# A change to a kernel

A Trainium2 kernel in raw Bass. Each change is traced through the code before it is run; then its result is given, and at the end why.

## The inputs

From the reference program:

~~~python
kernel_name = 'mk_adaln_d1_jaxref_r8_b6ec93'
~~~

The reference program's inputs, by name, type and shape:

~~~text
L0_attn_x: float32 [1, 2048, 128]
L0_attn_Wq: float32 [128, 1024]
L0_attn_bq: float32 [1024]
L0_attn_Wk: float32 [128, 256]
L0_attn_bk: float32 [256]
L0_attn_Wv: float32 [128, 256]
L0_attn_bv: float32 [256]
L0_attn_Wo: float32 [1024, 128]
L0_attn_bo: float32 [128]
L0_ffn_gate: float32 [128, 8]
L0_ffn_experts_w1: float32 [8, 128, 512]
L0_ffn_experts_w2: float32 [8, 512, 128]
L0_ffn_experts_w3: float32 [8, 128, 512]
L0_c: float32 [1, 128]
L0_wmod: float32 [128, 768]
~~~

## The kernel

This version passes the check below. Parts that the changes do not touch are left out, as marked.

~~~python
from contextlib import ExitStack
import numpy as np
import concourse.bass as bass
from concourse import mybir
ALU = mybir.AluOpType
ACT = mybir.ActivationFunctionType
AX = mybir.AxisListType
F32 = mybir.dt.float32
F32R = mybir.dt.float32r
BF16 = mybir.dt.bfloat16
P = 128
BANK = 512
HEAD = 64
HALF = HEAD // 2
LN_EPS = 1e-5
GATE_FLOOR = 0.25
MASKED = -1e30
ROPE_BASE = 10000.0
def rotary_tables(tokens):
    inv_freq = (1.0 / np.float32(ROPE_BASE) ** (np.arange(0, HEAD, 2, dtype=np.float32) / np.float32(HEAD)))
    angle = np.arange(tokens, dtype=np.float32)[:, None] * inv_freq.astype(np.float32)[None, :]
    cos, sin = np.cos(angle).astype(np.float32), np.sin(angle).astype(np.float32)
    return cos, np.concatenate([-sin, sin], 1)
def constants(tokens, experts):
    cos, sin = rotary_tables(tokens)
    row, col = np.arange(P)[:, None], np.arange(P)[None, :]
    earlier = np.arange(experts)[None, :] < np.arange(experts)[:, None]
    return {
        "k_cos": cos,
        "k_sin": sin,
        "k_ident": np.eye(P, dtype=np.float32),
        "k_causal": np.stack([np.where(col <= row, 0.0, MASKED), np.where(row <= col, 0.0, MASKED)], 1)
        .astype(np.float32),
        "k_earlier": np.broadcast_to(earlier.astype(np.float32).reshape(1, -1), (P, experts * experts)).copy(),
    }
def block_kernel(nc, x_in, Wq, bq, Wk, bk, Wv, bv, Wo, bo, gate, w1, w2, w3, c, wmod,
                 cos, sin, ident_in, causal_in, earlier_in, out):
    T, E = x_in.shape[1], x_in.shape[2]
    GROUPS = Wk.shape[1] // HEAD
    QH = Wq.shape[1] // HEAD // GROUPS
    PAIRS = QH // 2
    TILES = T // P
    QK = (QH + 1) * HEAD
    QKV = QK + HEAD
    NX, INNER = w1.shape[0], w1.shape[2]
    IT = INNER // P
    TB = BANK // P
    SCORE_BANKS, RING_BANKS = 3, 3
    CHUNKS = TILES // TB
    SCALE = float(HEAD) ** -0.5
    assert E == P and SCALE == 0.125 and QH == 4
    PAIR_STEPS = range(CHUNKS * PAIRS)
    N_J = CHUNKS * PAIRS
    def weight(x):
        if x[0] in ("s", "max"):
            _, J, m, t, b = x if x[0] == "max" else (x[0], x[1], x[4], x[3], x[2])
            part = 1.0 if b < J % N_J // PAIRS else ((t + 1) if x[0] == "max" else (TB - t)) / TB
            return part * (2.8 if x[0] == "max" else 2.0)
        return {"pv": 2.1, "qmax": 2.0, "proj": 3.0, "low": 3.0, "qk": 3.5, "poolsum": 0.01, "maxed": 0.5, "diagsum": 3.3, "quadsum": 0.01, "sum": 2.8,
                "rowsum": 7.0, "norm": 2.8, "out": 8.0}[x[0]]
    def maxima(J, m):
        return [("max", J, m, t, b) for t in range(TB) for b in range(J % N_J // PAIRS + 1)] + [("maxed", J, m)]
    def max_steps(J):
        first, second = maxima(J, 0), maxima(J, 1)
        return first + second[:3] + [("qmax", J, 0)] + second[3:]
    def parts(ch):
        i = ch * TB
        return [("proj", i), ("proj", i + 1), ("low", i), ("proj", i + 2), ("low", i + 1), ("proj", i + 3),
                ("low", i + 2), ("low", i + 3)]
    def turned(ch):
        return [("qk", ch * TB + t) for t in range(TB)]
    def tail_steps(J):
        steps = [("sum", J, m, piece) for m in range(2) for piece in range(3)]
        steps += [("rowsum", J), ("norm", J)]
        return steps + ([("out", J // PAIRS)] if J % PAIRS == PAIRS - 1 else [])
    def diag_steps(J):
        if J // PAIRS == CHUNKS - 1:
            return [("diagsum", J, m, part) for m in range(2) for part in range(2)]
        return [("poolsum", J, m, J // PAIRS) for m in range(2)]
    main = []
    starts, pending = [], []
    for J in PAIR_STEPS:
# ... lines 83 to 93 left out
    before = np.cumsum([0.0] + [weight(x) for x in main])
    begin = [float(before[k]) for k in starts]
    begin.append(begin[-1] + 30.0)
    def place(items, lo, hi):
        at = [begin[int(x)] + (x % 1) * (begin[int(x) + 1] - begin[int(x)]) for x in (lo, hi)]
        ends = np.cumsum([weight(x) for x in items])
        return [(at[0] + (at[1] - at[0]) * float(end - weight(x) / 2) / float(ends[-1]), x)
                for x, end in zip(items, ends)]
    def merge(*placed):
        return [x for _, x in sorted((y for items in placed for y in items), key=lambda y: y[0])]
    end = N_J
    side = [
# ... lines 106 to 110 left out
        place(parts(CHUNKS), 6.2, 7.0), place(turned(CHUNKS), 7.3, 7.4), place(max_steps(end), 7.4, 7.7),
        place(parts(CHUNKS + 1), 7.4, 7.95), place(maxima(end + 1, 0) + maxima(end + 1, 1), 7.75, 7.99),
        place([("qmax", end, 1)], 7.75, 7.76),
        place(turned(CHUNKS + 1), 8.0, 8.4), place([("qmax", end + 1, m) for m in range(2)], 8.4, 8.7),
        place(diag_steps(5), 6.0, 6.1), place(tail_steps(5), 6.25, 6.47),
        place(diag_steps(6) + tail_steps(6), 7.0, 7.45),
        place(diag_steps(7) + tail_steps(7), 8.0, 8.9),
    ] + [place([("qmax", J, 1)], J - 0.02, J - 0.01) for J in range(2, N_J)]\
      + [place(diag_steps(J), J + 1.0, J + 1.1) for J in range(5)]\
      + [place(tail_steps(J), J + 1.35, J + 1.8) for J in range(5)]
    body = [("values",)] + merge([(float(b), x) for b, x in zip(before, main)], [(begin[end], x) for x in pending],
                                 *side)
    lead_in = parts(CHUNKS) + turned(CHUNKS) + merge(
        place(max_steps(end) + [("qmax", end, 1)] + max_steps(end + 1) + [("qmax", end + 1, 1)], 0.0, 1.0), place(parts(CHUNKS + 1), 0.0, 1.0)) + turned(CHUNKS + 1)
    class Counts:
        def __init__(self, order):
            self.order = order
# ... lines 128 to 137 left out
                    "max": [(x, "dve")], "qmax": [(x, "act")], "rowsum": [(x, "dve")],
                    "out": [(x, "dve")],
                }.get(x[0], []):
                    self.slot_at[key] = len(self.engine_of)
                    self.engine_of.append(engine)
            self.vector_links = sum((x[0] == "maxed" and x[1] % N_J >= PAIRS)
                                    + (x[0] == "sum" and x[1] >= PAIRS and x[3] == 1) + 2 * (x[0] == "rowsum")
                                    for x in order)
        def emptied(self, key):
            n = self.slot_at[key]
            return self.engine_of[n], self.engine_of[:n + 1].count(self.engine_of[n])
    QUADS = 7
    quad_of, quad_owner = {}, []
    for x in body:
        if x[0] == "s" and x[3] == 0:
            _, J, q, _, m = x
            if q < J // PAIRS or q == 0:
                quad_of[J, m, q] = len(quad_owner)
                quad_owner.append((J, m, q))
    with ExitStack() as ctx:
        def sb(name, shape, dt=F32):
            return ctx.enter_context(nc.sbuf_tensor(name, shape, dt))
        def sem(name):
            return ctx.enter_context(nc.semaphore(name))
        PS = ctx.enter_context(nc.psum_tensor("PS", [P, 8, BANK], F32))
        SCORES, RING, AV = 0, 3, 6
        ident = sb("ident", [P, P])
        ident16 = sb("ident16", [P, P], BF16)
        causal16 = sb("causal16", [P, 2, P], BF16)
        cos_sb = sb("cos_sb", [P, TILES, HALF])
        sin_sb = sb("sin_sb", [P, TILES, HEAD])
        wqkv = sb("wqkv", [P, GROUPS + 1, QKV])
        bqkv = sb("bqkv", [P, GROUPS + 1, QKV])
        wo_sb = sb("wo_sb", [P, GROUPS, PAIRS, E])
        c_sb = sb("c_sb", [P, 1])
        ones = sb("ones", [P, HEAD])
        gate_sb = sb("gate_sb", [P, NX])
        modcol = sb("modcol", [P, 4])
        gates = sb("gates", [P, 2, E])
        XA = sb("XA", [P, TILES, E])
# ... lines 178 to 188 left out
        QT = sb("QT", [P, 2, QH, BANK], F32R)
        QMT = sb("QMT", [P, QH, BANK], F32R)
        KT = sb("KT", [P, 2, T], F32R)
        V = sb("V", [P, TILES, HEAD])
# ... lines 193 to 197 left out
        attnT = sb("attnT", [P, PAIRS, BANK])
        full = sb("full", [P, QUADS, TB, BANK])
        diag = sb("diag", [P, 2, TB, BANK])
        X = full[:, 0].rearrange("p a b -> p (a b)").rearrange("p (i e) -> p i e", e=E)
# ... lines 202 to 210 left out
        w2_gated = weights[:, :, 3 * INNER:3 * INNER + IT * E].rearrange("p n (t e) -> p n t e", e=E)
        silu_g = full[:, 5, 0:2, :]
        rank_gt = full[:, 6].rearrange("p a b -> p (a b)")[:, 0:TILES * NX * NX]\
            .rearrange("p (t a b) -> p t a b", a=NX, b=NX)
        rank_eq = diag[:, 0].rearrange("p a b -> p (a b)")[:, 0:TILES * NX * NX]\
            .rearrange("p (t a b) -> p t a b", a=NX, b=NX)
        earlier = full[:, 5, 2, 0:NX * NX].rearrange("p (a b) -> p a b", b=NX)
        logits, rank, tok_w = (full[:, 5, 3, n * TILES * NX:(n + 1) * TILES * NX]
                               .rearrange("p (t x) -> p t x", x=NX) for n in range(3))
        best = sb("best", [P, TILES])
        tok_sum = sb("tok_sum", [P, TILES])
        tok_wT = sb("tok_wT", [P, NX, TILES])
        ld_x, ld_mod, ld_const, ld_attn, ld_router = (
# ... lines 224 to 231 left out
        ring_filled, ring_act, ring_dve, vector_chain = (
            sem("ring_filled"), sem("ring_act"), sem("ring_dve"), sem("vector_chain"))
        max_ready, scores_ready, probs_ready, pv_done = (
            sem("max_ready"), sem("scores_ready"), sem("probs_ready"), sem("pv_done"))
        diag_added, sum_ready, attn_ready = sem("diag_added"), sem("sum_ready"), sem("attn_ready")
# ... lines 237 to 248 left out
        POOL_OPS = 4
# ... lines 250 to 258 left out
                (max_ready, k.get("maxed", 0)), (scores_ready, k.get("s", 0)), (probs_ready, k.get("s", 0)),
                (pv_done, k.get("pv", 0)), (sum_ready, k.get("sum", 0) // 3),
                (attn_ready, k.get("norm", 0)), (values_ready, k.get("values", 0)),
                (parts_ready, k.get("low", 0)), (low_ready, k.get("low", 0)), (q_max_ready, k.get("low", 0)),
            ]
        ring_sem = {"act": ring_act, "dve": ring_dve}
        lead, loop = Counts(lead_in), Counts(body)
        UNITS = CHUNKS * IT
        @block.sync
        def _(sp):
            sp.dma_start(X[:], x_in[0].rearrange("(i p) e -> p i e", p=P)).then_inc(ld_x, 16)
            sp.dma_start(wmod_sb[:], wmod).then_inc(ld_mod, 16)
            sp.dma_start(c_sb[:], c.rearrange("a e -> e a")).then_inc(ld_mod, 16)
            sp.dma_start(ident[:], ident_in).then_inc(ld_const, 16)
            sp.dma_start(causal[:], causal_in).then_inc(ld_const, 16)
            sp.dma_start(bo_sb[:], bo.partition_broadcast(P)).then_inc(ld_const, 16)
            sp.dma_start(wo_sb[:], Wo.rearrange("(g j p) e -> p g j e", p=P, j=PAIRS)).then_inc(ld_const, 16)
            q_cols, k_cols = slice(0, QH * HEAD), slice(QH * HEAD, QK)
            for m, (w, b, at) in enumerate(((Wq, bq, q_cols), (Wk, bk, k_cols), (Wv, bv, slice(QK, QKV)))):
                w_g, b_g = w.rearrange("e (g n) -> e g n", g=GROUPS), b.rearrange("(g n) -> g n", g=GROUPS)
                for lo, n in ((0, GROUPS), (GROUPS, 1)):
                    sp.dma_start(wqkv[:, lo:lo + n, at], w_g[:, 0:n]).then_inc(ld_attn, 16)
                    sp.dma_start(bqkv[:, lo:lo + n, at], b_g[0:n].partition_broadcast(P)).then_inc(ld_attn, 16)
            sp.dma_start(cos_sb[:], cos.rearrange("(i p) d -> p i d", p=P)).then_inc(ld_attn, 16)
            sp.dma_start(sin_sb[:], sin.rearrange("(i p) d -> p i d", p=P)).then_inc(ld_attn, 16)
            sp.dma_start(gate_sb[:], gate).then_inc(ld_attn, 16)
            def load_expert(e, b):
                sp.dma_start(w1_sb[:, b, :], w1[bass.ds(e, 1)].rearrange("o h i -> h (o i)")).then_inc(ld_w[b], 16)
                sp.dma_start(w3_sb[:, b, :], w3[bass.ds(e, 1)].rearrange("o h i -> h (o i)")).then_inc(ld_w[b], 16)
                sp.dma_start(w2_sb[:, b, :, :], w2[bass.ds(e, 1)].rearrange("o (t p) h -> p (o t) h", p=P))\
                  .then_inc(ld_w[b], 16)
            def end_walk(n):
                for s, count in loop_sems(n):
                    if count:
                        sp.wait_ge(s, count)
                sp.wait_ge(engine_through, 4)
                for s, count in loop_sems(n):
                    if count:
                        sp.sem_clear(s)
                sp.sem_clear(engine_through)
                sp.sem_inc(group_go, 1)
            end_walk(lead)
            with sp.Fori(0, GROUPS) as g:
                end_walk(loop)
            sp.dma_start(full[:, 5, 2, 0:NX * NX], earlier_in).then_inc(ld_router, 16)
            for b in range(2):
                load_expert(b, b)
            with sp.Fori(0, NX // 2 - 1) as turn:
                e0 = turn * 2
                for b in range(2):
                    sp.wait_ge(y_filled, (e0 + b + 1) * CHUNKS)
                    load_expert(e0 + 2 + b, b)
            sp.wait_ge(y_added, NX * TILES)
            sp.dma_start(out[0].rearrange("(i p) e -> p i e", p=P), XA[:]).then_inc(stored, 16)
            sp.wait_ge(stored, 16)
        @block.gpsimd
        def _(pool):
            chain = [0]
            def link(ins):
                chain[0] += 1
                ins.then_inc(pool_chain, 1)
                return chain[0]
            def gate_w2(b):
                nc.gpsimd.tensor_tensor(w2_gated[:, b], w2_sb[:, b],
                                        gates[:, 1:2, :].broadcast_to([P, IT, E]), ALU.mult).then_inc(w2_ready, 1)
            nc.gpsimd.memset(ones[:], 1.0)
            nc.gpsimd.memset(k_split[:, :, 1, HEAD:HEAD + 1].bitcast(F32), 1.0)
            nc.gpsimd.memset(k_split[:, :, 1, HEAD + 1:P].bitcast(F32), 0.0)
            nc.gpsimd.memset(q_max[:, :, :, :, HEAD + 1:P].bitcast(F32), 0.0)
            for r in range(1, TB):
                last = nc.gpsimd.memset(diag[:, :, r, 0:r * P], 0.0)
            last.then_inc(pads_ready, 1)
            pool.wait_ge(ld_attn, 240)
            def walk(n, ends):
                chain[0] = 0
                for x in n.order:
                    if x[0] == "proj":
                        rotary(n, x)
                    elif x[0] == "poolsum":
                        _, J, m, q = x
                        ch = J // PAIRS
                        if q > 1:
                            pool.wait_ge(pool_added, n.at["poolsum", J, m, q - 1] + 1)
                        if q < ch:
                            pool.wait_ge(pv_done, n.at["pv", J, q, TB - 1] + 1)
                            a, b = quad_of[J, m, q] % QUADS, quad_of[J, m, q - 1] % QUADS
                            nc.gpsimd.tensor_tensor(full[:, a], full[:, a], full[:, b], ALU.add)\
                              .then_inc(pool_added, 1)
                            continue
                        pool.wait_ge(probs_ready, n.at["s", J, ch, TB - 1, m] + 1)
                        acc = full[:, quad_of[J, m, max(ch - 1, 0)] % QUADS]
                        if ch:
                            pool.wait_ge(pv_done, n.at["pv", J, ch - 1, TB - 1] + 1)
                            for r in range(TB):
                                last = nc.gpsimd.tensor_tensor(acc[:, r, r * P:BANK], acc[:, r, r * P:BANK],
                                                               diag[:, m, r, r * P:BANK], ALU.add)
                        else:
                            for r in range(0, TB, 2):
                                last = nc.gpsimd.tensor_tensor(acc[:, r // 2, r * P:BANK], diag[:, m, r, r * P:BANK],
                                                               diag[:, m, r + 1, r * P:BANK], ALU.add)
                        last.then_inc(pool_added, 1)
                pool.sem_inc(engine_through, 1)
                pool.wait_ge(group_go, ends)
# ... lines 362 to 386 left out
            def gate_w2(b):
                nc.gpsimd.tensor_tensor(w2_gated[:, b], w2_sb[:, b],
                                        gates[:, 1:2, :].broadcast_to([P, IT, E]), ALU.mult).then_inc(w2_ready, 1)
# ... lines 390 to 393 left out
            with pool.Fori(0, NX // 2 - 1) as turn:
                e0 = turn * 2
                for b in range(2):
                    pool.wait_ge(ld_w[b], e0 * 24 + 96)
                    pool.wait_ge(y_filled, (e0 + b + 1) * CHUNKS)
                    gate_w2(b)
        @block.scalar
        def _(act):
            act.wait_ge(ld_mod, 32)
            nc.scalar.activation(silu_c[:], c_sb[:, 0:1].broadcast_to([P, P]), ACT.Silu).then_inc(silu_c_ready, 1)
            def norm(k):
                act.wait_ge(var_ready, k + 1)
                nc.scalar.activation(rstd[:], moments[:, :, 1], ACT.Sqrt).then_inc(std_ready, 1)
                if k == 0:
                    act.wait_ge(mod_ready, 1)
                for r in range(CHUNKS):
                    act.wait_ge(norm_transposed, k * CHUNKS + r + 1)
                    nc.scalar.activation(hT[:, r * TB:(r + 1) * TB, :].rearrange("p a b -> p (a b)"), PS[:, r, :],
                                         ACT.Identity, bias=modcol[:, 2 * k:2 * k + 1],
                                         scale=modcol[:, 2 * k + 1:2 * k + 2]).then_inc(hT_ready, 1)
            norm(0)
            def ring_to(n, dst, key, width, shape=None):
                slot = n.slot_at[key]
                act.wait_ge(ring_filled, slot + 1)
                src = PS[:, RING + slot % RING_BANKS, 0:width]
                if shape:
                    src = src.rearrange("p (a b) -> p a b", a=shape)
                nc.scalar.activation(dst, src, ACT.Copy).then_inc(ring_act, 1)
            def exps(n, x):
                _, J, q, r, m = x
                ch = J // PAIRS
                bank = SCORES + n.at[x] % SCORE_BANKS
                if q < ch:
                    k = quad_of[J, m, q]
                    if r == 0 and k >= QUADS:
                        oJ, om, oq = quad_owner[k - QUADS]
                        if oq >= oJ // PAIRS - 1:
                            act.wait_ge(ring_filled, n.slot_at["rowsum", oJ] + 1)
                        else:
                            if ("poolsum", oJ, om, oq + 1) in n.at:
                                act.wait_ge(pool_added, n.at["poolsum", oJ, om, oq + 1] + 1)
                            else:
                                act.wait_ge(quad_added, n.at["quadsum", oJ, om, TB - 1] // TB + 1)
                    act.wait_ge(scores_ready, n.at[x] + 1)
                    nc.scalar.activation(full[:, k % QUADS, r, :], PS[:, bank, :], ACT.Exp).then_inc(probs_ready, 1)
                else:
                    if r == 0 and J > 0:
                        act.wait_ge(pv_done, n.at["pv", J - 1, (J - 1) // PAIRS, TB - 1] + 1)
                        if ("poolsum", J - 1, m, (J - 1) // PAIRS) in n.at:
                            act.wait_ge(pool_added, n.at["poolsum", J - 1, m, (J - 1) // PAIRS] + 1)
                        else:
                            act.wait_ge(diag_added, n.at["diagsum", J - 1, m, 1] // 2 + 1)
                    act.wait_ge(scores_ready, n.at[x] + 1)
                    nc.scalar.activation(diag[:, m, r, r * P:BANK], PS[:, bank, r * P:BANK], ACT.Exp)\
                      .then_inc(probs_ready, 1)
            def round_parts(n, x):
                b, ch = x[1] % TB, x[1] // TB
                act.wait_ge(rotated_ready, n.at[x] + 1)
                if ("k", x[1] - TB) in n.slot_at:
                    act.wait_ge(ring_filled, n.slot_at["k", x[1] - TB] + 1)
                q = rotated[:, b % 2, 0:QH * HEAD].rearrange("p (h n) -> p h n", n=HEAD)
                k = rotated[:, b % 2, QH * HEAD:QK].unsqueeze(1).broadcast_to([P, 2, HEAD])
                nc.scalar.copy(q_split[:, b, :, 0, :], q)
                nc.scalar.copy(k_split[:, b, 0, :].rearrange("p (a n) -> p a n", a=2), k).then_inc(parts_ready, 1)
                nc.scalar.copy(q_max[:, ch % 2, b, :, 0:HEAD], q).then_inc(q_max_ready, 1)
            def walk(n, ends):
                for x in n.order:
                    if x[0] == "low":
                        round_parts(n, x)
                    elif x[0] == "qk":
                        i = x[1] % TILES
                        ch, t = divmod(i, TB)
                        ring_to(n, QT[:, ch % 2, :, t * P:(t + 1) * P], ("q",) + x[1:], QH * P, QH)
                        ring_to(n, KT[:, :, i * P:(i + 1) * P], ("k",) + x[1:], 2 * P, 2)
                    elif x[0] == "qmax":
                        ring_to(n, QMT[:, 2 * (x[1] % PAIRS) + x[2], :], x, BANK)
                    elif x[0] == "s":
                        exps(n, x)
                    elif x[0] == "values":
                        nc.scalar.copy(V[:, 0:2 * TB, :], V_next[:]).then_inc(values_ready, 1)
                act.sem_inc(engine_through, 1)
                act.wait_ge(group_go, ends)
# ... lines 476 to 482 left out
            with act.Fori(0, NX // 2) as turn:
                e0 = turn * 2
                for u in range(2 * UNITS):
                    act.wait_ge(gu_filled, e0 * UNITS + u + 1)
                    nc.scalar.activation(silu_g[:, u % 2, :], PS[:, 2 * (u % 2), :], ACT.Silu).then_inc(silu_ready, 1)
        @block.vector
        def _(dve):
            chain = [0]
            def link(ins):
                chain[0] += 1
                ins.then_inc(dve_chain, 1)
                dve.wait_ge(dve_chain, chain[0])
            def norm(k, source):
                for i in range(TILES):
                    last = nc.vector.bn_stats(stats[:, i, :], source[:, i, :])
                link(last)
                for i in range(TILES):
                    last = nc.vector.bn_aggr(moments[:, i, :], stats[:, i, :])
                link(last)
                nc.vector.tensor_scalar(moments[:, :, 1], moments[:, :, 1], LN_EPS, None, ALU.add)\
                  .then_inc(var_ready, 1)
                dve.wait_ge(std_ready, k + 1)
                link(nc.vector.reciprocal(rstd[:], rstd[:]))
                for i in range(TILES):
                    last = nc.vector.tensor_scalar(X[:, i, :], source[:, i, :], moments[:, i, 0:1], rstd[:, i:i + 1],
                                                   ALU.subtract, ALU.mult)
                    if i % TB == TB - 1:
                        last.then_inc(norm_ready, 1)
# ... lines 511 to 515 left out
            nc.vector.tensor_scalar(gate_abs[:], gate_abs[:], GATE_FLOOR, None, ALU.max)
            nc.vector.tensor_scalar(gate_sign[:], ga_gb, 0.0, 2.0, ALU.is_ge, ALU.mult)
            nc.vector.tensor_copy(modcol[:, 0:4:2], PS[:, 6, 0:4:2])
            link(nc.vector.tensor_scalar(modcol[:, 1:4:2], PS[:, 6, 1:4:2], 1.0, None, ALU.add))
            link(nc.vector.scalar_tensor_tensor(out=gates[:], in0=gate_sign[:], scalar=-1.0, in1=gate_abs[:],
                                                op0=ALU.add, op1=ALU.mult))
            dve.wait_ge(ld_const, 64)
            nc.vector.tensor_copy(ident16[:], ident[:])
            nc.vector.tensor_copy(causal16[:], causal[:])
            link(nc.vector.tensor_tensor(gate_bo[:], gates[:, 0, :], bo_sb[:], ALU.mult))
            dve.wait_ge(ld_x, 16)
            nc.vector.tensor_tensor(XA[:], X[:], gate_bo[:].unsqueeze(1).broadcast_to([P, TILES, E]), ALU.add)
            for g in range(GROUPS):
                last = nc.vector.tensor_tensor(wo_sb[:, g], wo_sb[:, g],
                                               gates[:, 0:1, :].broadcast_to([P, PAIRS, E]), ALU.mult)
            link(last)
            dve.sem_inc(mod_ready, 1)
            norm(0, X)
            dve.wait_ge(ld_attn, 240)
# ... lines 535 to 539 left out
            def vlink(ins):
                vlinks[0] += 1
                ins.then_inc(vector_chain, 1)
                dve.wait_ge(vector_chain, vlinks[0])
            def step(n, x, g):
                def ring_wait(key):
                    dve.wait_ge(ring_filled, n.slot_at[key] + 1)
                    return RING + n.slot_at[key] % RING_BANKS
                kind = x[0]
                if kind == "proj":
# ... lines 550 to 557 left out
                    nc.vector.tensor_tensor(v, PS[:, bank, QK:QKV],
                                            bqkv[:, bass.ds(g, 1), QK:QKV].rearrange("p o n -> p (o n)"), ALU.add)\
                      .then_inc(ring_dve, 1)
                elif kind == "low":
                    b = x[1] % TB
# ... lines 563 to 568 left out
                elif kind == "max":
# ... lines 570 to 573 left out
                    if ch == 0:
                        nc.vector.tensor_reduce(q_max[:, 0, t, 2 * (J % PAIRS) + m, HEAD:HEAD + 1],
                                                PS[:, bank, 0:width], AX.X, ALU.max, negate=True).then_inc(ring_dve, 1)
                    else:
                        nc.vector.reduce_max(part_max[:, t, b:b + 1], PS[:, bank, 0:width], AX.X).then_inc(ring_dve, 1)
                elif kind == "maxed":
                    _, J, m = x
                    ch = J % N_J // PAIRS
                    dve.wait_ge(ring_dve, n.emptied(("max", J, m, TB - 1, ch))[1])
                    if ch:
                        vlink(nc.vector.tensor_reduce(q_max[:, ch % 2, :, 2 * (J % PAIRS) + m, HEAD],
                                                      part_max[:, :, 0:ch + 1], AX.X, ALU.max, negate=True))
                    dve.sem_inc(max_ready, 1)
                elif kind == "quadsum":
                    _, J, m, k = x
                    q = CHUNKS - 2
                    if k == 0:
                        dve.wait_ge(pv_done, n.at["pv", J, q, TB - 1] + 1)
                        dve.wait_ge(pool_added, n.at["poolsum", J, m, q - 1] + 1)
                    a, b = quad_of[J, m, q] % QUADS, quad_of[J, m, q - 1] % QUADS
                    last = nc.vector.tensor_tensor(full[:, a, k], full[:, a, k], full[:, b, k], ALU.add)
                    if k == TB - 1:
                        last.then_inc(quad_added, 1)
                elif kind == "diagsum":
                    _, J, m, part = x
                    ch = J // PAIRS
                    acc = full[:, quad_of[J, m, ch - 1] % QUADS]
                    if part == 0:
                        dve.wait_ge(probs_ready, n.at["s", J, ch, TB - 1, m] + 1)
                        dve.wait_ge(quad_added, n.at["quadsum", J, m, TB - 1] // TB + 1)
                    for r in ((0, 3), (1, 2))[part]:
                        last = nc.vector.tensor_tensor(acc[:, r, r * P:BANK], acc[:, r, r * P:BANK],
                                                       diag[:, m, r, r * P:BANK], ALU.add)
                    if part == 1:
                        last.then_inc(diag_added, 1)
                elif kind == "sum":
                    _, J, m, piece = x
                    ch = J // PAIRS
                    acc = full[:, quad_of[J, m, max(ch - 1, 0)] % QUADS]
                    if piece == 0:
                        if ("poolsum", J, m, ch) in n.at:
                            dve.wait_ge(pool_added, n.at["poolsum", J, m, ch] + 1)
                        else:
                            dve.wait_ge(diag_added, n.at["diagsum", J, m, 1] // 2 + 1)
                    if ch == 0:
                        if piece == 2:
                            nc.vector.tensor_tensor(acc[:, 0, 2 * P:BANK], acc[:, 0, 2 * P:BANK],
                                                    acc[:, 1, 2 * P:BANK], ALU.add).then_inc(sum_ready, 1)
                    elif piece < 2:
                        ins = nc.vector.tensor_tensor(acc[:, piece], acc[:, piece], acc[:, piece + 2], ALU.add)
                        if piece == 1:
                            vlink(ins)
                    else:
                        nc.vector.tensor_tensor(acc[:, 0], acc[:, 0], acc[:, 1], ALU.add).then_inc(sum_ready, 1)
                elif kind == "rowsum":
                    J = x[1]
                    bank = ring_wait(x)
                    nc.vector.transpose(sum_cols[:], PS[:, bank, :]).then_inc(ring_dve, 1)
                    dve.wait_ge(ring_dve, n.emptied(x)[1])
                    vlink(nc.vector.reciprocal(inv_cols[:], sum_cols[:, 0:BANK:32]))
                    vlink(nc.vector.transpose(inv_rows[:].rearrange("p (a b) -> p a b", b=32),
                                              inv_cols[:].unsqueeze(2).broadcast_to([P, BANK // 32, 32])))
                elif kind == "norm":
                    J = x[1]
                    dve.wait_ge(pv_done, n.at["pv", J, J // PAIRS, TB - 1] + 1)
                    nc.vector.tensor_tensor(attnT[:, J % PAIRS, :], PS[:, AV + J % 2, :], inv_rows[:], ALU.mult)\
                      .then_inc(attn_ready, 1)
                elif kind == "out":
                    bank = ring_wait(x)
                    ch = x[1]
                    rows = XA[:, ch * TB:(ch + 1) * TB, :].rearrange("p a b -> p (a b)")
                    nc.vector.tensor_tensor(rows, rows, PS[:, bank, :], ALU.add).then_inc(ring_dve, 1)
            dve.wait_ge(pads_ready, 1)
            def walk(n, g, ends):
                vlinks[0] = 0
                for x in n.order:
                    step(n, x, g + 1 if x[0] == "proj" and x[1] >= TILES else g)
                dve.sem_inc(engine_through, 1)
                dve.wait_ge(group_go, ends)
            walk(lead, -1, 1)
            with dve.Fori(0, GROUPS) as g:
                walk(loop, g, g + 2)
            norm(1, XA)
            dve.wait_ge(router_filled, 1)
            dve.wait_ge(ld_router, 16)
            link(nc.vector.tensor_copy(logits[:], PS[:, 4, 0:TILES * NX].rearrange("p (t x) -> p t x", x=NX)))
            mine_x = logits[:].unsqueeze(3).broadcast_to([P, TILES, NX, NX])
            other = logits[:].unsqueeze(2).broadcast_to([P, TILES, NX, NX])
            nc.vector.reduce_max(best[:], logits[:], AX.X)
# ... lines 663 to 683 left out
            def gate_up(e0, u):
                dve.wait_ge(silu_ready, e0 * UNITS + u + 1)
                ch, it = divmod(u, IT)
                nc.vector.tensor_tensor(hidden[:, ch % 2, it, :], silu_g[:, u % 2, :], PS[:, 2 * (u % 2) + 1, :],
                                        ALU.mult).then_inc(hidden_ready, 1)
            def add_expert(e0, ch):
                dve.wait_ge(y_filled, e0 * CHUNKS + ch + 1)
                e = e0 + ch // CHUNKS
                for t in range(TB):
                    i = ch % CHUNKS * TB + t
                    nc.vector.scalar_tensor_tensor(
                        out=XA[:, i, :], in0=PS[:, 4 + ch % 2, t * P:(t + 1) * P],
                        scalar=tok_wT[:, bass.ds(e, 1), i:i + 1].rearrange("p o t -> p (o t)"), in1=XA[:, i, :],
                        op0=ALU.mult, op1=ALU.add).then_inc(y_added, 1)
# ... lines 698 to 706 left out
        def _(pe):
            pe.wait_ge(ld_mod, 32)
            pe.wait_ge(silu_c_ready, 1)
            for m in range(2):
                nc.tensor.matmul(PS[:, 4 + m, 0:3 * E], silu_c[:], wmod_sb[:, 3 * m * E:3 * (m + 1) * E],
                                 start=True, stop=True)
            for n, m in enumerate((0, 1, 3, 4)):
                last = nc.tensor.matmul(PS[:, 6, n:n + 1], wmod_sb[:, m * E:(m + 1) * E], silu_c[:, 0:1],
                                        start=True, stop=True)
            last.then_inc(mod_filled, 1)
            def norm(k):
                if k == 0:
                    pe.wait_ge(ld_const, 64)
                for r in range(CHUNKS):
                    pe.wait_ge(norm_ready, k * CHUNKS + r + 1)
                    for t in range(TB):
                        last = nc.tensor.transpose(PS[:, r, t * P:(t + 1) * P], X[:, r * TB + t, :], ident[:])
                    last.then_inc(norm_transposed, 1)
            norm(0)
            pe.wait_ge(ld_attn, 240)
            pe.wait_ge(hT_ready, CHUNKS)
            known = {}
            def need(s, value):
                if known.get(id(s), 0) < value:
                    known[id(s)] = value
                    pe.wait_ge(s, value)
            def step(n, x, g):
                def ring_bank(key):
                    k = n.slot_at[key]
                    if k >= RING_BANKS:
                        engine = n.engine_of[k - RING_BANKS]
                        need(ring_sem[engine], n.engine_of[:k - RING_BANKS + 1].count(engine))
                    return RING + k % RING_BANKS
                def taken(key):
                    if key in n.slot_at:
                        engine, count = n.emptied(key)
                        need(ring_sem[engine], count)
                kind = x[0]
                if kind == "proj":
                    nc.tensor.matmul(PS[:, ring_bank(x), 0:QKV], hT[:, x[1] % TILES, :],
                                     wqkv[:, bass.ds(g, 1), :].rearrange("p o n -> p (o n)"),
                                     start=True, stop=True).then_inc(ring_filled, 1)
                elif kind == "qk":
                    i = x[1]
                    need(low_ready, n.at["low", i] + 1)
                    bank = ring_bank(("q", i))
                    for h in range(QH):
                        last = nc.tensor.transpose(PS[:, bank, h * P:(h + 1) * P],
                                                   q_split[:, i % TB, h].rearrange("p a b -> p (a b)").bitcast(F32),
                                                   ident[:])
                    last.then_inc(ring_filled, 1)
                    bank = ring_bank(("k", i))
                    for m in range(2):
# ... lines 760 to 762 left out
                elif kind == "max":
# ... lines 764 to 771 left out
                    if last_bank:
                        last = nc.tensor.matmul(PS[:, bank, w - P:w], ident16[:], causal16[:, 0, :],
                                                start=False, stop=True)
                    last.then_inc(ring_filled, 1)
                elif kind == "qmax":
                    _, J, m = x
# ... lines 778 to 781 left out
                    for t in range(TB):
                        last = nc.tensor.transpose(PS[:, bank, t * P:(t + 1) * P],
                                                   q_max[:, J // PAIRS % 2, t, 2 * (J % PAIRS) + m, :].bitcast(F32),
                                                   ident[:])
                    last.then_inc(ring_filled, 1)
                elif kind == "s":
                    _, J, q, r, m = x
# ... lines 789 to 804 left out
                    last.then_inc(scores_ready, 1)
                elif kind == "pv":
                    _, J, q, r = x
                    ch = J // PAIRS
                    need(probs_ready, n.at["s", J, q, r, 1] + 1)
                    need(values_ready, 1)
                    if q == 0 and r == 0 and J >= 2:
                        need(attn_ready, J - 1)
                    kt = q * TB + r
                    q0 = r * P if q == ch else 0
                    for m in range(2):
                        pT = full[:, quad_of[J, m, q] % QUADS, r, :] if q < ch else diag[:, m, r, q0:BANK]
                        last = nc.tensor.matmul(PS[HEAD * m:HEAD * (m + 1), AV + J % 2, q0:BANK], V[:, kt, :],
                                                pT, start=(kt == 0), stop=(kt == ch * TB + TB - 1))
                    last.then_inc(pv_done, 1)
                elif kind == "rowsum":
                    J = x[1]
                    need(sum_ready, 2 * J + 2)
                    bank = ring_bank(x)
                    for m in range(2):
                        acc = full[:, quad_of[J, m, max(J // PAIRS - 1, 0)] % QUADS, 0, :]
                        last = nc.tensor.matmul(PS[HEAD * m:HEAD * (m + 1), bank, :], ones[:], acc,
                                                start=True, stop=True)
                    last.then_inc(ring_filled, 1)
                elif kind == "out":
                    ch = x[1]
                    need(attn_ready, PAIRS * (ch + 1))
                    bank = ring_bank(x)
                    for t in range(TB):
                        for j in range(PAIRS):
                            last = nc.tensor.matmul(PS[:, bank, t * P:(t + 1) * P], attnT[:, j, t * P:(t + 1) * P],
                                                    wo_sb[:, bass.ds(g, 1), j, :].rearrange("p o n -> p (o n)"),
                                                    start=(j == 0), stop=(j == PAIRS - 1))
                    last.then_inc(ring_filled, 1)
            pe.wait_ge(pads_ready, 1)
            pe.wait_ge(q_scaled, 1)
            def walk(n, g, ends):
                known.clear()
                for x in n.order:
                    step(n, x, g + 1 if x[0] == "proj" and x[1] >= TILES else g)
                pe.sem_inc(engine_through, 1)
                pe.wait_ge(group_go, ends)
            walk(lead, -1, 1)
            with pe.Fori(0, GROUPS) as g:
                walk(loop, g, g + 2)
            norm(1)
            pe.wait_ge(hT_ready, 2 * CHUNKS)
            for i in range(TILES):
                last = nc.tensor.matmul(PS[:, 4, i * NX:(i + 1) * NX], hT[:, i, :], gate_sb[:], start=True, stop=True)
            last.then_inc(router_filled, 1)
            pe.wait_ge(logits_ready, 1)
            def gate_up(e0, u):
                b, it, ch = u // UNITS, u % IT, u % UNITS // IT
                if u % UNITS == 0:
                    pe.wait_ge(ld_w[b], e0 * 24 + 48)
                if u >= 2:
                    pe.wait_ge(hidden_ready, e0 * UNITS + u - 1)
                for m, w in enumerate((w1_sb, w3_sb)):
                    last = nc.tensor.matmul(PS[:, 2 * (u % 2) + m, :], w[:, b, it * P:(it + 1) * P],
                                            hT[:, ch * TB:(ch + 1) * TB, :].rearrange("p a b -> p (a b)"),
                                            start=True, stop=True)
                last.then_inc(gu_filled, 1)
            def down(e0, ch):
                b = ch // CHUNKS
                if ch % CHUNKS == 0:
                    pe.wait_ge(w2_ready, e0 + b + 1)
                pe.wait_ge(hidden_ready, e0 * UNITS + (ch + 1) * IT)
                if ch >= 2:
                    pe.wait_ge(y_added, e0 * TILES + (ch - 1) * TB)
                for t in range(TB):
                    for it in range(IT):
# ... lines 876 to 887 left out
_INS = ["L0_attn_x", "L0_attn_Wq", "L0_attn_bq", "L0_attn_Wk", "L0_attn_bk", "L0_attn_Wv", "L0_attn_bv",
        "L0_attn_Wo", "L0_attn_bo", "L0_ffn_gate", "L0_ffn_experts_w1", "L0_ffn_experts_w2",
        "L0_ffn_experts_w3", "L0_c", "L0_wmod"]
_OUTS = [((1, 2048, 128), "float32")]
def kernel(**inputs):
# ... lines 893 to 900 left out
    for name, a in laid.items():
        arrays[f"in_{name}_dram"] = a
        args.append(nc.dram_tensor(f"in_{name}_dram", a.shape, _mybir.dt.from_np(a.dtype), kind="ExternalInput").ap())
    for i, (shape, dtype) in enumerate(_OUTS):
        dt = _mybir.dt.from_np(_np.dtype(dtype))
        args.append(nc.dram_tensor(f"out_{i}_dram", shape, dt, kind="ExternalOutput").ap())
# ... lines 907 to 910 left out
~~~

## The check

Each version is built for the chip and then run in the instruction-level simulator with its race detector on. The run must end, and the outputs must be finite and agree with the reference within bounds. A version can fail by a data race, a semaphore race, a deadlock, NaN or inf, wrong values, a read of memory that it has not written, or a refusal by the build. The simulator fills memory that was never written with NaN and refuses most reads of bytes that still belong to an earlier tile.

## Change 1, to the kernel above

~~~diff
--- before.py
+++ after.py
@@ -114,10 +114,11 @@
         place(turned(CHUNKS + 1), 8.0, 8.4), place([("qmax", end + 1, m) for m in range(2)], 8.4, 8.7),
         place(diag_steps(5), 6.0, 6.1), place(tail_steps(5), 6.25, 6.47),
         place(diag_steps(6) + tail_steps(6), 7.0, 7.45),
-        place(diag_steps(7) + tail_steps(7), 8.0, 8.9),
+        place(tail_steps(-1), 0.02, 0.9), place(diag_steps(7), 8.1, 8.4),
     ] + [place([("qmax", J, 1)], J - 0.02, J - 0.01) for J in range(2, N_J)]\
       + [place(diag_steps(J), J + 1.0, J + 1.1) for J in range(5)]\
       + [place(tail_steps(J), J + 1.35, J + 1.8) for J in range(5)]
+    closing = tail_steps(-1)
     body = [("values",)] + merge([(float(b), x) for b, x in zip(before, main)], [(begin[end], x) for x in pending],
                                  *side)
     lead_in = parts(CHUNKS) + turned(CHUNKS) + merge(
@@ -141,11 +142,14 @@
                     self.slot_at[key] = len(self.engine_of)
                     self.engine_of.append(engine)
             self.vector_links = sum((x[0] == "maxed" and x[1] % N_J >= PAIRS)
-                                    + (x[0] == "sum" and x[1] >= PAIRS and x[3] == 1) + 2 * (x[0] == "rowsum")
+                                    + (x[0] == "sum" and x[1] not in range(PAIRS) and x[3] == 1) + 2 * (x[0] == "rowsum")
                                     for x in order)
         def emptied(self, key):
             n = self.slot_at[key]
             return self.engine_of[n], self.engine_of[:n + 1].count(self.engine_of[n])
+    def acc_quad(J, m):
+        J = J % N_J
+        return quad_of[J, m, max(J // PAIRS - 1, 0)] % QUADS
     QUADS = 7
     quad_of, quad_owner = {}, []
     for x in body:
@@ -154,6 +158,7 @@
             if q < J // PAIRS or q == 0:
                 quad_of[J, m, q] = len(quad_owner)
                 quad_owner.append((J, m, q))
+    assert len(quad_owner) % QUADS == 0
     with ExitStack() as ctx:
         def sb(name, shape, dt=F32):
             return ctx.enter_context(nc.sbuf_tensor(name, shape, dt))
@@ -168,7 +173,7 @@
         sin_sb = sb("sin_sb", [P, TILES, HEAD])
         wqkv = sb("wqkv", [P, GROUPS + 1, QKV])
         bqkv = sb("bqkv", [P, GROUPS + 1, QKV])
-        wo_sb = sb("wo_sb", [P, GROUPS, PAIRS, E])
+        wo_sb = sb("wo_sb", [P, 1 + GROUPS, PAIRS, E])
         c_sb = sb("c_sb", [P, 1])
         ones = sb("ones", [P, HEAD])
         gate_sb = sb("gate_sb", [P, NX])
@@ -262,7 +267,7 @@
                 (parts_ready, k.get("low", 0)), (low_ready, k.get("low", 0)), (q_max_ready, k.get("low", 0)),
             ]
         ring_sem = {"act": ring_act, "dve": ring_dve}
-        lead, loop = Counts(lead_in), Counts(body)
+        lead, loop, last_out = Counts(lead_in), Counts(body), Counts(closing)
         UNITS = CHUNKS * IT
         @block.sync
         def _(sp):
@@ -272,7 +277,9 @@
             sp.dma_start(ident[:], ident_in).then_inc(ld_const, 16)
             sp.dma_start(causal[:], causal_in).then_inc(ld_const, 16)
             sp.dma_start(bo_sb[:], bo.partition_broadcast(P)).then_inc(ld_const, 16)
-            sp.dma_start(wo_sb[:], Wo.rearrange("(g j p) e -> p g j e", p=P, j=PAIRS)).then_inc(ld_const, 16)
+            wo_g = Wo.rearrange("(g j p) e -> p g j e", p=P, j=PAIRS)
+            sp.dma_start(wo_sb[:, 1:1 + GROUPS], wo_g).then_inc(ld_const, 16)
+            sp.dma_start(wo_sb[:, 0:1], wo_g[:, 0:1]).then_inc(ld_const, 16)
             q_cols, k_cols = slice(0, QH * HEAD), slice(QH * HEAD, QK)
             for m, (w, b, at) in enumerate(((Wq, bq, q_cols), (Wk, bk, k_cols), (Wv, bv, slice(QK, QKV)))):
                 w_g, b_g = w.rearrange("e (g n) -> e g n", g=GROUPS), b.rearrange("(g n) -> g n", g=GROUPS)
@@ -327,6 +334,8 @@
             nc.gpsimd.memset(q_max[:, :, :, :, HEAD + 1:P].bitcast(F32), 0.0)
             for r in range(1, TB):
                 last = nc.gpsimd.memset(diag[:, :, r, 0:r * P], 0.0)
+            for m in range(2):
+                last = nc.gpsimd.memset(full[:, acc_quad(-1, m)], 1.0)
             last.then_inc(pads_ready, 1)
             pool.wait_ge(ld_attn, 240)
             def walk(n, ends):
@@ -346,7 +355,7 @@
                               .then_inc(pool_added, 1)
                             continue
                         pool.wait_ge(probs_ready, n.at["s", J, ch, TB - 1, m] + 1)
-                        acc = full[:, quad_of[J, m, max(ch - 1, 0)] % QUADS]
+                        acc = full[:, acc_quad(J, m)]
                         if ch:
                             pool.wait_ge(pv_done, n.at["pv", J, ch - 1, TB - 1] + 1)
                             for r in range(TB):
@@ -425,6 +434,8 @@
                 bank = SCORES + n.at[x] % SCORE_BANKS
                 if q < ch:
                     k = quad_of[J, m, q]
+                    if r == 0 and k in (QUADS - 2, QUADS - 1):
+                        act.wait_ge(ring_filled, n.slot_at["rowsum", -1] + 1)
                     if r == 0 and k >= QUADS:
                         oJ, om, oq = quad_owner[k - QUADS]
                         if oq >= oJ // PAIRS - 1:
@@ -519,13 +530,14 @@
             link(nc.vector.tensor_scalar(modcol[:, 1:4:2], PS[:, 6, 1:4:2], 1.0, None, ALU.add))
             link(nc.vector.scalar_tensor_tensor(out=gates[:], in0=gate_sign[:], scalar=-1.0, in1=gate_abs[:],
                                                 op0=ALU.add, op1=ALU.mult))
-            dve.wait_ge(ld_const, 64)
+            dve.wait_ge(ld_const, 80)
+            nc.vector.memset(PS[:, AV + 1, :], 0.0)
             nc.vector.tensor_copy(ident16[:], ident[:])
             nc.vector.tensor_copy(causal16[:], causal[:])
             link(nc.vector.tensor_tensor(gate_bo[:], gates[:, 0, :], bo_sb[:], ALU.mult))
             dve.wait_ge(ld_x, 16)
             nc.vector.tensor_tensor(XA[:], X[:], gate_bo[:].unsqueeze(1).broadcast_to([P, TILES, E]), ALU.add)
-            for g in range(GROUPS):
+            for g in range(1 + GROUPS):
                 last = nc.vector.tensor_tensor(wo_sb[:, g], wo_sb[:, g],
                                                gates[:, 0:1, :].broadcast_to([P, PAIRS, E]), ALU.mult)
             link(last)
@@ -597,7 +609,7 @@
                 elif kind == "diagsum":
                     _, J, m, part = x
                     ch = J // PAIRS
-                    acc = full[:, quad_of[J, m, ch - 1] % QUADS]
+                    acc = full[:, acc_quad(J, m)]
                     if part == 0:
                         dve.wait_ge(probs_ready, n.at["s", J, ch, TB - 1, m] + 1)
                         dve.wait_ge(quad_added, n.at["quadsum", J, m, TB - 1] // TB + 1)
@@ -609,8 +621,8 @@
                 elif kind == "sum":
                     _, J, m, piece = x
                     ch = J // PAIRS
-                    acc = full[:, quad_of[J, m, max(ch - 1, 0)] % QUADS]
-                    if piece == 0:
+                    acc = full[:, acc_quad(J, m)]
+                    if piece == 0 and J >= 0:
                         if ("poolsum", J, m, ch) in n.at:
                             dve.wait_ge(pool_added, n.at["poolsum", J, m, ch] + 1)
                         else:
@@ -635,13 +647,15 @@
                                               inv_cols[:].unsqueeze(2).broadcast_to([P, BANK // 32, 32])))
                 elif kind == "norm":
                     J = x[1]
-                    dve.wait_ge(pv_done, n.at["pv", J, J // PAIRS, TB - 1] + 1)
+                    if J >= 0:
+                        dve.wait_ge(pv_done, n.at["pv", J, J // PAIRS, TB - 1] + 1)
                     nc.vector.tensor_tensor(attnT[:, J % PAIRS, :], PS[:, AV + J % 2, :], inv_rows[:], ALU.mult)\
                       .then_inc(attn_ready, 1)
                 elif kind == "out":
                     bank = ring_wait(x)
                     ch = x[1]
-                    rows = XA[:, ch * TB:(ch + 1) * TB, :].rearrange("p a b -> p (a b)")
+                    i = ch % CHUNKS * TB
+                    rows = XA[:, i:i + TB, :].rearrange("p a b -> p (a b)")
                     nc.vector.tensor_tensor(rows, rows, PS[:, bank, :], ALU.add).then_inc(ring_dve, 1)
             dve.wait_ge(pads_ready, 1)
             def walk(n, g, ends):
@@ -653,6 +667,9 @@
             walk(lead, -1, 1)
             with dve.Fori(0, GROUPS) as g:
                 walk(loop, g, g + 2)
+            vlinks[0] = 0
+            for x in last_out.order:
+                step(last_out, x, GROUPS)
             norm(1, XA)
             dve.wait_ge(router_filled, 1)
             dve.wait_ge(ld_router, 16)
@@ -716,7 +733,7 @@
             last.then_inc(mod_filled, 1)
             def norm(k):
                 if k == 0:
-                    pe.wait_ge(ld_const, 64)
+                    pe.wait_ge(ld_const, 80)
                 for r in range(CHUNKS):
                     pe.wait_ge(norm_ready, k * CHUNKS + r + 1)
                     for t in range(TB):
@@ -808,8 +825,8 @@
                     ch = J // PAIRS
                     need(probs_ready, n.at["s", J, q, r, 1] + 1)
                     need(values_ready, 1)
-                    if q == 0 and r == 0 and J >= 2:
-                        need(attn_ready, J - 1)
+                    if q == 0 and r == 0 and J >= 1:
+                        need(attn_ready, n.at["norm", J - 2] + 1)
                     kt = q * TB + r
                     q0 = r * P if q == ch else 0
                     for m in range(2):
@@ -819,21 +836,21 @@
                     last.then_inc(pv_done, 1)
                 elif kind == "rowsum":
                     J = x[1]
-                    need(sum_ready, 2 * J + 2)
+                    need(sum_ready, 2 * n.at[x] + 2)
                     bank = ring_bank(x)
                     for m in range(2):
-                        acc = full[:, quad_of[J, m, max(J // PAIRS - 1, 0)] % QUADS, 0, :]
+                        acc = full[:, acc_quad(J, m), 0, :]
                         last = nc.tensor.matmul(PS[HEAD * m:HEAD * (m + 1), bank, :], ones[:], acc,
                                                 start=True, stop=True)
                     last.then_inc(ring_filled, 1)
                 elif kind == "out":
                     ch = x[1]
-                    need(attn_ready, PAIRS * (ch + 1))
+                    need(attn_ready, n.at["norm", PAIRS * ch + PAIRS - 1] + 1)
                     bank = ring_bank(x)
                     for t in range(TB):
                         for j in range(PAIRS):
                             last = nc.tensor.matmul(PS[:, bank, t * P:(t + 1) * P], attnT[:, j, t * P:(t + 1) * P],
-                                                    wo_sb[:, bass.ds(g, 1), j, :].rearrange("p o n -> p (o n)"),
+                                                    wo_sb[:, bass.ds(g + (ch >= 0), 1), j, :].rearrange("p o n -> p (o n)"),
                                                     start=(j == 0), stop=(j == PAIRS - 1))
                     last.then_inc(ring_filled, 1)
             pe.wait_ge(pads_ready, 1)
@@ -847,6 +864,9 @@
             walk(lead, -1, 1)
             with pe.Fori(0, GROUPS) as g:
                 walk(loop, g, g + 2)
+            known.clear()
+            for x in last_out.order:
+                step(last_out, x, GROUPS)
             norm(1)
             pe.wait_ge(hT_ready, 2 * CHUNKS)
             for i in range(TILES):
~~~

### Trace

1. The hunks in order.
- Schedule: `tail_steps(7)` gives way to `tail_steps(-1)` at 0.02 to 0.9 of the body. `diag_steps(7)` stays in the body, and `closing = tail_steps(-1)` is new.
- `vector_links`, `acc_quad`, assert: J = -1 counts as linked; quads are found by J % 8.
- `wo_sb`: 1 + GROUPS slots, slot 0 a copy of group 0; a fifth `ld_const` DMA.
- `last_out`: a Counts for the closing steps.
- Pool: memset of 1.0 into `full[:, acc_quad(-1, m)]` before `pads_ready`.
- ACT `exps`: a wait on rowsum -1 for k = 5, 6.
- DVE: `ld_const` 80, memset of PSUM bank 7, an extra gated `wo_sb` slot; diagsum uses `acc_quad`; sum, norm and out accept J = -1; closing steps before `norm(1, XA)`.
- PE: `ld_const` 80, counts through `n.at`, `wo_sb` index `g + (ch >= 0)`, closing steps before `norm(1)`.

2. Negative indices. For J = -1, `-1 % PAIRS` is 1, so `tail_steps(-1)` ends in `("out", -1)`. AV + J % 2 is bank 7, `attnT` slot is 1, ch is -1, and the XA rows begin at `-1 % 4 * 4` = 12. These are the places of pair 7. In sum, ch = -1 is not 0, so the three-piece form runs, and `x[1] not in range(PAIRS)` counts its link.

3. Quads. Chunk 0 owns 4 entries (two pairs, two halves), chunk 1 owns 4, chunk 2 owns 8 and chunk 3 owns 12: 28 in all, and 28 % 7 = 0, so the assert holds. With the blocks issued in ascending q, pair 7's q = 2 entries are 26 and 27, slots 5 and 6. The new wait on k in (5, 6) names the same slots. Those k belong to pair 2 or 3, after rowsum -1 in the body, so ACT cannot overwrite an accumulator before PE has read it, and no cycle forms.

4. Semaphore counts. Does PE's wait match? In the body, norm -1 has index 0. Pair 1's pv needs `n.at["norm", -1] + 1` = 1; pair 7's needs norm 5, index 6, so 7. Rowsum -1 needs `sum_ready` 2, pair 0's needs 4. The totals stay 8 norms and 16 sums, which `loop_sems` takes from the counts. In the closing pass the semaphores have been cleared by `end_walk(loop)`: rowsum is slot 0 (bank 3), out is slot 1 (bank 4), and both ring counts start from 1. `known.clear()` and `vlinks[0] = 0` match the clear.

5. `ld_const`: ident, causal, bo and two `wo_sb` DMAs give 5 × 16 = 80, which both visible waits ask for. The `wo_sb` index: loop trip g takes slot g for ch = -1 (group g - 1) and g + 1 for the rest; closing takes slot GROUPS. These indices agree.

6. First trip, g = 0. Who writes what the dummy tail reads? The quads hold 1.0, ordered by `pads_ready`; rowsum is 4 × 128 = 512, finite. Bank 7 is 0 by the DVE memset, a legal fp32 write, and norm -1 writes zeros into `attnT[:, 1, :]`. Then `out` runs `for j in range(PAIRS)` and reads `attnT[:, 0]` too. The printed writer of slot 0 is norm of an even pair; norm 0 is placed at 1.35 to 1.8, after `out` -1 at 0.9 or earlier. The lead walk has no norm. No hunk initialises slot 0.

7. Consequence of step 6. `wo_sb` slot 0 is a real gated copy, not zero. So whatever sits in `attnT[:, 0]` is added into XA rows 12 to 15. If the bytes are untouched they are NaN; if a startup buffer is laid over them in unprinted lines they are finite garbage. Either way the result is bad; which kind is not settled by the printed lines.

8. Later trips. `attnT[:, 0]` holds pair 6's norm of the previous trip, kept across the barrier. Diagsum 7 ends in the previous body, and the engines pass `group_go` before sum -1. Pair 0's norm overwrites slot 0 only after DVE's `out` -1 has waited for PE's `ring_filled`. This part holds.

9. The end of the loop. Before the change every tail lay inside a walk, so `end_walk(loop)` stood between the last tail and what follows. Now the closing tail runs after the last `group_go`. What else runs there? SP, after its loop, issues at once `sp.dma_start(full[:, 5, 2, 0:NX * NX], earlier_in)`. No wait stands between `end_walk(loop)` and that DMA.

10. DVE's closing sum for m = 0, piece 0 is `acc[:, piece] + acc[:, piece + 2]` with acc = `full[:, 5]`: it reads `full[:, 5, 2, :]`, the very bytes of that DMA. DVE waits only for the last `group_go`, the same event that SP itself raises before issuing the DMA. `ld_router` is awaited only later, after `norm(1, XA)`. Nothing orders the read and the write. The question whether slot 5 is right is answered by step 3 and by the new `k in (QUADS - 2, QUADS - 1)` line.

11. A second place after the loop: closing `out` writes XA rows 12 to 15 with `.then_inc(ring_dve, 1)`, and `norm(1, XA)` starts with `bn_stats(stats[:, i, :], source[:, i, :])` with no wait on that increment. The Trainium skill's VectorE page says that the drain does not make a same-engine read after write safe and that a semaphore is one remedy. It also lists one intervening DVE op as a remedy, and 12 bn_stats precede row 12; on the chip this may hold, but no semaphore orders it. The code itself waits on its own `quad_added` and `diag_added` in such cases.

12. Bank reuse after closing: PE's transposes into bank 3 wait for `norm_ready`, raised by DVE after its linked read of bank 3. The router matmul in bank 4 waits for `hT_ready`, which follows from norm steps issued after `out`. These close.

13. Weighing. Three faults stand: an unwritten or foreign `attnT` slot 0 on the first trip, the router-constant DMA over quad 5 during the closing sum, and the unfenced XA read. The DMA against the sum is an unordered pair whatever is laid over `attnT`, and a race detector sees it independently of values. The `attnT` read comes earlier in time and could show first as NaN or as an unwritten read. The forecast is a data race, with NaN as the nearest alternative.

Verdict before the run: it fails with a data race (chance of passing: 3 in 100).

### Result

The version read memory that it had not written, or went out of bounds.

~~~text
RuntimeError: Attempt to read data for sbuf tensor attnT (id: 40) accessed memory that's uninitialized
~~~

## Trying a fix

Step 6 found this: the uninitialized attnT (id 40) is pair slot 0, read by the first trip's out -1. A DVE memset before the walks fills it. Steps 10 and 11 stand too: SP and DVE need waits for the closing out's ring_dve count.

~~~diff
--- before.py
+++ after.py
@@ -308,4 +308,5 @@
             with sp.Fori(0, GROUPS) as g:
                 end_walk(loop)
+            sp.wait_ge(ring_dve, last_out.emptied(("out", -1))[1])
             sp.dma_start(full[:, 5, 2, 0:NX * NX], earlier_in).then_inc(ld_router, 16)
             for b in range(2):
@@ -659,4 +660,5 @@
                     nc.vector.tensor_tensor(rows, rows, PS[:, bank, :], ALU.add).then_inc(ring_dve, 1)
             dve.wait_ge(pads_ready, 1)
+            nc.vector.memset(attnT[:, 0, :], 0.0)
             def walk(n, g, ends):
                 vlinks[0] = 0
@@ -671,4 +673,5 @@
             for x in last_out.order:
                 step(last_out, x, GROUPS)
+            dve.wait_ge(ring_dve, last_out.emptied(("out", -1))[1])
             norm(1, XA)
             dve.wait_ge(router_filled, 1)
~~~

The memset precedes norm -1 on DVE, whose attn_ready releases PE's out -1, so both slots are zero on the first trip. In the closing pass rowsum and out raise ring_dve to 2 after the clear; waiting for 2 orders SP's loads and DVE's bn_stats behind the tail, and no cycle forms. The remaining risk is left-out lines: startup buffers under quads 5 and 6, or a Pool or ACT access after the loop. A pass is likely. Chance of passing: 76 in 100.

The patched version passed the check.

The run confirms that the memset of `attnT[:, 0, :]` ends the unwritten read and that the rest of the check passes; the patched version was not run on a chip. The two `ring_dve` waits were not tested alone, so neither is proven necessary. SP's wait for `out` is later than the closing sum needs, and it gives up any overlap of the first expert loads with the closing tail.

## Why change 1 failed

The rule comes from the check: no read of unwritten memory. Before the change the first `out` came only after both norms of its chunk, so both pair slots held data.

The printed lines show a second fault, which no run reported: a DMA may write bytes that an engine other than its issuer reads only after a wait that covers the read. Before the change `end_walk(loop)` gave that order for every tail.

A chip would be harmed by the first fault too (not run): by the code, whatever SBUF held in slot 0 would be multiplied by the gated copy of group 0's weights and added into XA rows 12 to 15.

The trace in hindsight. Step 6 found the cause, but step 13 ranked it wrongly. It put the `earlier_in` DMA first, although that DMA is issued after the whole loop, while the read of step 6 belongs to the first trip. Step 13 itself says the read "comes earlier in time", then gives NaN as the alternative. It mentions "an unwritten read" but drops it from the forecast, though the check names that as a failure of its own. Step 7's doubt about a buffer laid over `attnT` had no printed support: `attnT = sb("attnT", [P, PAIRS, BANK])` is a tensor of its own, and no printed startup line writes it.

The order gap of steps 9 and 10 is real in the printed lines, given that pair 7 ends in slots 5 and 6; step 3 takes this from a block order that stands in left-out lines, and the new wait on `k in (QUADS - 2, QUADS - 1)` agrees with it. The failing run stopped before it, so no run showed it; the patched version closes it, and fences the XA read of step 11. The counts in steps 3 to 5 recount correctly. Step 1's "0.02 to 0.9 of the body" is wrong: `place` takes positions in pair steps through `begin[int(x)]`, so that range lies within the first pair's step; step 6's order of `out` -1 before norm 0 holds.

To carry over. When a tail step is moved ahead of its producers in a loop and the first trip runs on dummy data, check every slot that its inner loops read, here both `attnT` slots, for a write before that read. Among several faults, rank first the one that every schedule meets earliest.
